# A change to a kernel

A Trainium2 kernel in raw Bass. Each change is traced through the code before it is run; then its result is given, and at the end why.

## The inputs

From the reference program:

~~~python
kernel_name = 'mk_vit_tower_cls_d1_tok_img1024_r4_7347ae'
~~~

The reference program's inputs, by name, type and shape:

~~~text
x: float32 [16, 3, 112, 112]
cls_tok: float32 [1, 1, 256]
L0_tok_W: float32 [256, 768]
L0_attn_Wq: float32 [256, 256]
L0_attn_bq: float32 [256]
L0_attn_Wk: float32 [256, 256]
L0_attn_bk: float32 [256]
L0_attn_Wv: float32 [256, 256]
L0_attn_bv: float32 [256]
L0_attn_Wo: float32 [256, 256]
L0_attn_bo: float32 [256]
L0_ffn_gate_w: float32 [16, 256]
L0_ffn_w_gate: float32 [16, 256, 128]
L0_ffn_w_up: float32 [16, 256, 128]
L0_ffn_w_down: float32 [16, 128, 256]
L0_ffn_ws_gate: float32 [256, 128]
L0_ffn_ws_up: float32 [256, 128]
L0_ffn_ws_down: float32 [128, 256]
~~~

## The kernel

This version passes the check below. Parts that the changes do not touch are left out, as marked.

~~~python
from contextlib import ExitStack
import concourse.bass as bass
from concourse import mybir
F32 = mybir.dt.float32
BF16 = mybir.dt.bfloat16
ALU = mybir.AluOpType
ACT = mybir.ActivationFunctionType
AX = mybir.AxisListType
P = 128
BATCH = 16
SEQ = 50
DIM = 256
KD = DIM // P
HEADS = 16
HD = DIM // HEADS
TILES = BATCH // 2
TT = 2 * SEQ
SECOND = 64
ROWS = SECOND + SEQ
TOKENS = BATCH * SEQ
PATCH_IN = 768
KP = PATCH_IN // P
KH = KP // 2
WARM = 12
IDLE = 4
EXPERTS = 16
NEXP = EXPERTS + 1
FF = 128
WEXP = KD * 2 * FF + DIM
PAIRS = HEADS // 2
GROUPS = P // (2 * HD)
VCOL = 2 * HD + 2
VHALF = PAIRS * (HD + 1)
HALF_TILES = TILES // 2
HALF = HALF_TILES * TT
EPS = 1e-5
LN_COUNT = DIM
SLOTS = P
EXTRA = (2 * TOKENS - EXPERTS) // SLOTS
PARTS = EXPERTS + EXTRA
STEPS = -(-TOKENS // SLOTS) - 1
STRIDE = (STEPS + 1) * SLOTS
XG_ROWS = EXPERTS * STRIDE + SLOTS
FILL = 14
FIRST_FILL = 10
RANK = 288
LOOK = 3
WEIGHTS_BY = (5, 6, 5)
COUNT_COLS = TT + P + EXPERTS
MARK = 16384
CHUNK_COLS = EXPERTS * STEPS + EXPERTS + 1
XBUF = 8
YBUF = 4
XROW = DIM + 1
NOWHERE = 4.0 * TOKENS
BY_ACT = TILES - 2
BY_PE = (1, 3, 5, 7)
BY_DVE = (0, 2, 4, 6)
EVEN = 96
LAST_WARM = 32
I32 = mybir.dt.int32
U32 = mybir.dt.uint32
SWAP = [(i // HD) * HD + (i + HD // 2) % HD for i in range(32)]
def vit_block(nc, x_patches, w_patch, cls_rows, w_q, w_k, w_v, w_o, biases, bo_row,
              w_experts, w_route, c_rope, c_ident, c_mask, c_spread, c_kmask,
              c_iota, c_count, c_chunk, c_target, xg, yt, out):
    with ExitStack() as ctx:
        def sb(name, shape, dt=F32):
            return ctx.enter_context(nc.sbuf_tensor(name, shape, dt))
        def spare_of(tensor, first, width):
            return tensor[:, :, :].rearrange("p t d -> p (t d)")[:, first:first + width]
        def sem(name):
            return ctx.enter_context(nc.semaphore(name))
        bank = [ctx.enter_context(nc.psum_tensor(f"bank{i}", [P, 512], F32)) for i in range(4)]
        score_ps = ctx.enter_context(nc.psum_tensor("score_ps", [P, GROUPS, 512], F32))
# ... lines 76 to 82 left out
        bo = sb("bo", [TT, DIM])
# ... lines 84 to 87 left out
        mask_f = sb("mask_f", [ROWS, 4 * SEQ])
        spread_f = sb("spread_f", [ROWS, ROWS])
        mask = sb("mask", [ROWS, 4 * SEQ], BF16)
        spread = sb("spread", [ROWS, ROWS], BF16)
# ... lines 92 to 95 left out
        hb = sb("hb", [TT, TILES, DIM])
# ... lines 97 to 145 left out
        through = sb("through", [TT, EXPERTS])
# ... lines 147 to 162 left out
        warm_ready = sem("warm_ready")
        small_in = sem("small_in")
        cls_in = sem("cls_in")
        ident_in = sem("ident_in")
        wqk_in = sem("wqk_in")
        wvo_in = sem("wvo_in")
        vbd_cleared = sem("vbd_cleared")
# ... lines 170 to 174 left out
        h_ready = sem("h_ready")
        hb_ready = sem("hb_ready")
# ... lines 177 to 183 left out
        hlnQ_ready = sem("hlnQ_ready")
        proj_done = sem("proj_done")
        qb_ready = sem("qb_ready")
# ... lines 187 to 189 left out
        v_done = sem("v_done")
        v_ready = sem("v_ready")
        mask_ready = sem("mask_ready")
# ... lines 193 to 214 left out
        zero_ready = sem("zero_ready")
        xg_filled = sem("xg_filled")
# ... lines 217 to 249 left out
        def wait_rows(engine, t):
            if t < BY_ACT:
                engine.wait_ge(row_act, t + 1)
            else:
                engine.wait_ge(row_dve, t - BY_ACT + 1)
        def shared_ps(half, o):
            return (score_ps[:, 0, :], score_ps[:, 3, :], bank[0], bank[1])[2 * half + o]
        def filling(first, end):
            block = zero.rearrange("p (o d) -> p o d", o=1).to_broadcast([P, (end - first) // (P * FILL), FILL * XROW])
            return xg[first:end, :].rearrange("(p n r) d -> p n (r d)", p=P, r=FILL), block
        def wait_back(engine, t):
            engine.wait_ge(back_in[t], 16)
            engine.wait_ge(back_rest, 16)
        by_token = yt.rearrange("(t p i) d -> p t i d", t=TILES, i=2)
        def sum_ps(n):
            return (bank[2], bank[3], score_ps[:, 3, :], bank[1])[n][0:TT, 0:DIM]
        def project_ps(j):
            return score_ps[:, j % 2, :] if j <= HALF_TILES else bank[3][:, :]
        def values_ps(t):
            return score_ps[0:TT, 2 + t % 2, 0:DIM] if t < TILES - 2 else bank[2][0:TT, 0:DIM]
        def tile_scores():
            return score_ps[0:ROWS, :, 0:4 * SEQ].rearrange("p g (s k) -> p g s k", k=SEQ)
        @block.sync
        def _(sp):
            sp.dma_start(xp[:, 0, 0:KH * TT], x_patches[:, 0, 0:KH * TT]).then_inc(x0_in[0], 16)
            sp.dma_start(wp[:, KH:KP, :], w_patch[:, KH:KP, :]).then_inc(wp_in[1], 16)
            for t in range(1, TILES):
                sp.dma_start(xp[:, t, :], x_patches[:, t, :]).then_inc(x_in[t], 16)
            sp.dma_start(wq[:, :, :], w_q).then_inc(wqk_in, 16)
            sp.dma_start(wk[:, :, :], w_k).then_inc(wqk_in, 16)
            sp.dma_start(bias[:, :], biases).then_inc(small_in, 16)
            sp.dma_start(bo[:, :], bo_row.partition_broadcast(TT)).then_inc(small_in, 16)
            sp.dma_start(wroute[:, :, :], w_route).then_inc(small_in, 16)
            sp.dma_start(rope[:, :, :], c_rope).then_inc(small_in, 16)
            sp.dma_start(mask_f[:, :], c_mask).then_inc(small_in, 16)
            sp.dma_start(spread_f[:, :], c_spread).then_inc(small_in, 16)
            sp.dma_start(kmask[:, :], c_kmask).then_inc(small_in, 16)
            sp.dma_start(iota[:, :], c_iota).then_inc(small_in, 16)
            sp.dma_start(wv[:, :, :], w_v).then_inc(wvo_in, 16)
            sp.dma_start(wo[:, :, :], w_o).then_inc(wvo_in, 16)
# ... lines 290 to 313 left out
            def load_rows(n):
                if n >= XBUF:
                    sp.wait_ge(xT_done, n - XBUF + 1)
                    sp.wait_ge(goal_ready, n - XBUF + 1)
                first = n * STRIDE if n < EXPERTS else first_row[n - EXPERTS]
                sp.dma_start(xrows[:, n % XBUF, :], xg[bass.ds(first, SLOTS), :]).then_inc(x_rows_in[n % XBUF], 16)
# ... lines 320 to 336 left out
        def _(pool):
# ... lines 338 to 343 left out
            def inverse_deviation(n):
                if n == 0:
                    pool.wait_ge(power_ready, 2)
                pool.wait_ge(mv_ready, n + 1)
                nc.gpsimd.tensor_scalar(ve[:, n:n + 1], mv[:, n, 1:2], EPS, None, ALU.add).then_inc(ve_ready, 1)
                pool.wait_ge(ve_ready, n + 1)
                nc.gpsimd.tensor_tensor(rstd[:, n:n + 1], ve[:, n:n + 1], power[:, :], ALU.pow).then_inc(rstd_ready, 1)
            def times_cosine(j):
                pool.wait_ge(qb_ready, j + 1)
                cos = rope[:, 0:1, :].to_broadcast([P, HALF // SEQ, SEQ])
                nc.gpsimd.tensor_tensor(qc[:, j % 2, :].rearrange("p (b s) -> p b s", s=SEQ),
                                        qb[:, j % 2, :].rearrange("p (b s) -> p b s", s=SEQ),
                                        cos, ALU.mult).then_inc(qc_ready, 1)
            for n in range(TILES - 1):
                inverse_deviation(n)
            pool.wait_ge(small_in, 16 * 8)
            times_cosine(0)
            times_cosine(1)
            inverse_deviation(TILES - 1)
            for j in range(2, 5):
                times_cosine(j)
            pool.wait_ge(h_ready, TILES)
            for t in range(TILES):
                if t % 3 == 0 and t > 0:
                    times_cosine(4 + t // 3)
                nc.gpsimd.tensor_tensor(hb[:, t, :], h[:, t, :], bo[:, :], ALU.add).then_inc(hb_ready, 1)
            times_cosine(7)
            pool.wait_ge(count_in, 32)
            nc.gpsimd.tensor_copy(count[:, :], count_f[:, :]).then_inc(count_ready, 1)
            pool.wait_ge(target_in, 16)
            pool.wait_ge(v_in[0], 64)
            nc.gpsimd.tensor_copy(hlnA[:, :, DIM], target[:, 0, :]).then_inc(tagged, 1)
            nc.gpsimd.tensor_copy(hlnB[:, :, DIM], target[:, 1, :]).then_inc(tagged, 1)
            def rows_to_slots(t):
                if t == 0:
                    pool.wait_ge(tagged, 2)
                    pool.wait_ge(xg_filled, 48)
                pool.wait_ge(slot_ready, t + 1)
                wait_rows(pool, t)
                nc.gpsimd.indirect_dma_start(
                    out=xg[:, :], out_offset=bass.IndirectOffsetOnAxis(ap=slot[:, t, 0:1], axis=0),
                    in_=hlnA[:, t, :], in_offset=None).then_inc(scattered, 16)
            def second_to_slots(t):
                pool.wait_ge(second_in[t], 16)
                nc.gpsimd.indirect_dma_start(
                    out=xg[:, :], out_offset=bass.IndirectOffsetOnAxis(ap=slot[:, t, 1:2], axis=0),
                    in_=hlnB[:, t, :], in_offset=None).then_inc(scattered, 16)
# ... lines 391 to 413 left out
        def _(act):
# ... lines 415 to 418 left out
            def turned_rows(t):
                act.wait_ge(lnT_done, t + 1)
                nc.scalar.copy(hlnQ[:, :, t, :],
                               lnT_ps[t % 2][:, 0:KD * TT].rearrange("p (c s) -> p c s", c=KD)).then_inc(hlnQ_ready, 1)
            def biased(j):
                act.wait_ge(proj_done, j + 1)
                if j >= 2:
                    act.wait_ge(rope_done, j - 1)
                nc.scalar.activation(qb[:, j % 2, :], project_ps(j)[:, 0:HALF], ACT.Identity,
                                     bias=bias[:, (j % 4):(j % 4) + 1]).then_inc(qb_ready, 1)
            def mask_keys(j):
                half, c = j // 4, (j % 4) // 2
                act.wait_ge(rope_done, j + 1)
                for i in range(2):
                    dst = kM[:, c, i, half * HALF_TILES:(half + 1) * HALF_TILES, :].rearrange("p t s -> p (t s)")
                    nc.scalar.activation(dst, kf[:, (j // 2) % 2, :], ACT.Copy,
                                         scale=kmask[:, i:i + 1]).then_inc(kM_ready, 1)
            def value_rows(t):
                act.wait_ge(v_done, t + 1)
                if t == 0:
                    act.wait_ge(ones_ready, 1)
                nc.scalar.copy(v_rows[:, t, :, :, 0:HD],
                               values_ps(t).rearrange("p (i n d) -> p i n d", i=2, d=HD)
                               ).then_inc(v_ready, 1)
            for t in range(5):
                turned_rows(t)
                if t == 1:
                    act.wait_ge(zero_ready, 2)
                    act.dma_start(*filling(0, FIRST_FILL * STRIDE)).then_inc(xg_filled, 16)
            act.wait_ge(small_in, 16 * 8)
            biased(0)
            biased(1)
            turned_rows(5)
            biased(2)
            mask_keys(1)
            biased(3)
            value_rows(0)
            value_rows(1)
            turned_rows(6)
            value_rows(2)
            value_rows(3)
            turned_rows(7)
            biased(4)
            mask_keys(3)
            value_rows(4)
            value_rows(5)
            biased(5)
            def exponentials(t):
                act.wait_ge(shift_done, t + 1)
                if t >= 2:
                    act.wait_ge(pt_done, 2 * (t - 1))
                nc.scalar.activation(probs[:, t % 2, :], shifted[:, t % 2, :], ACT.Exp).then_inc(exp_done, 1)
            def turned_probs(t, c):
                if t >= 2 and c == 0:
                    act.wait_ge(o_done, t - 1)
                act.wait_ge(pt_done, 2 * t + c + 1)
                nc.scalar.copy(probsT[:, t % 2, c * GROUPS:(c + 1) * GROUPS, :],
                               bank[c][0:TT, 0:GROUPS * ROWS].rearrange("p (n q) -> p n q", n=GROUPS)).then_inc(ptev, 1)
            def turned_outs(t):
                act.wait_ge(ot_done, t + 1)
                for c in range(KD):
                    src = bank[3][:, c * P:(c + 1) * P].rearrange("p (b s) -> p b s", b=2)[:, :, 0:SEQ]
                    nc.scalar.activation(attnT[:, c, t, :].rearrange("p (b s) -> p b s", b=2), src, ACT.Identity,
                                         bias=bias[:, 4 + c:5 + c]).then_inc(attnT_ready, 1)
            def normal_rows(t):
                act.wait_ge(offset_ready, t + 1)
                nc.scalar.activation(hlnA[:, t, 0:DIM], h[:, t, :], ACT.Identity, bias=shiftm[:, t:t + 1],
                                     scale=rstd[:, TILES + t:TILES + t + 1]).then_inc(row_act, 1)
            def turned_normals(t):
                act.wait_ge(lnT_done, TILES + t + 1)
                nc.scalar.copy(hlnT[:, :, t, :],
                               bank[1][:, 0:KD * TT].rearrange("p (c s) -> p c s", c=KD)).then_inc(hlnT_ready, 1)
            def gate_exponentials(t):
                act.wait_ge(gate_done, t + 1)
                if t == 0:
                    act.wait_ge(power_ready, 2)
                nc.scalar.activation(ge[:, t, :], bank[3][0:TT, 0:EXPERTS], ACT.Exp, scale=-1.0).then_inc(gexp_ready, 1)
                act.wait_ge(gexp_ready, t + 1)
                nc.scalar.activation(gs[:, t, :], ge[:, t, :], ACT.Identity, bias=minus[:, :], scale=-1.0).then_inc(gs_ready, 1)
            exponentials(0)
            value_rows(6)
            for t in range(TILES - 1):
                if t >= 4:
                    gate_exponentials(t - 4)
                turned_probs(t, 0)
                turned_probs(t, 1)
                if t == 0:
                    mask_keys(5)
                    value_rows(7)
                    biased(6)
                if t == 1:
                    biased(7)
                if t >= 2:
                    turned_outs(t - 2)
                if t == 2:
                    mask_keys(7)
                if t >= 3:
                    normal_rows(t - 3)
                exponentials(t + 1)
                if t >= 3:
                    turned_normals(t - 3)
            turned_probs(7, 0)
            gate_exponentials(3)
            turned_outs(5)
# ... lines 523 to 539 left out
            def rows_over(n):
                act.wait_ge(xT_done, n + 1)
                if n >= 3:
                    act.wait_ge(gu_done, n - 2)
                nc.scalar.copy(xT[:, n % 3, :, :],
                               bank[2 + n % 2][:, 0:KD * SLOTS].rearrange("p (c s) -> p c s", c=KD)).then_inc(xT_ready, 1)
            def gate_silu(n):
                act.wait_ge(gu_done, n + 1)
                if n >= 2:
                    act.wait_ge(act_ready, n - 1)
                nc.scalar.activation(sg[:, n % 2, :], bank[n % 2][:, 0:FF], ACT.Silu).then_inc(silu_ready, 1)
            def acts_over(n):
                act.wait_ge(actT_done, n - EXPERTS + 1)
                act.wait_ge(y_done, n - 2)
                nc.scalar.copy(actT[:, n % 3, :], score_ps[:, 2, 0:SLOTS]).then_inc(actT_ready, 1)
            def weight_diagonals(n):
                if n == 0:
                    act.wait_ge(weights_ready, 1)
                for i in range(2):
                    nc.scalar.activation(diag[:, 2 * n + i, :], ident[0:TT, 0:TT], ACT.Copy,
                                         scale=top[:, 4 + i, BY_PE[n]:BY_PE[n] + 1]).then_inc(diag_ready, 1)
# ... lines 561 to 578 left out
        def _(dve):
            steps = [0]
            def in_order(instruction):
                steps[0] += 1
                instruction.then_inc(dve_step, 1)
                dve.wait_ge(dve_step, steps[0])
            def statistics(n, rows):
                in_order(nc.vector.bn_stats(stats[:, :], rows))
                nc.vector.bn_aggr(mv[:, n, :], stats[:, :]).then_inc(mv_ready, 1)
            def normalise(n, t):
                dve.wait_ge(rstd_ready, n + 1)
                if n >= 2:
                    dve.wait_ge(lnT_done, n - 1)
                nc.vector.tensor_scalar(hln[:, t % 2, :], h[:, t, :], mv[:, n, 0:1], rstd[:, n:n + 1],
                                        ALU.subtract, ALU.mult).then_inc(hln_ready, 1)
# ... lines 594 to 596 left out
            def embedded(t):
                dve.wait_ge(tok_done, t + 1)
                nc.vector.tensor_tensor(h[:, t, :], bank[t % 2][0:TT, 0:DIM], cls[:, :], ALU.add).then_inc(h_ready, 1)
                dve.wait_ge(h_ready, t + 1)
                statistics(t, h[:, t, :])
            def rotate(j):
                half, c, keys = j // 4, (j % 4) // 2, j % 2
                dve.wait_ge(qb_ready, j + 1)
                in_order(nc.vector.stream_shuffle(qs[:, j % 2, :], qb[:, j % 2, :], SWAP))
                sine = rope[:, 1:2, :].to_broadcast([P, HALF // SEQ, SEQ])
                in_order(nc.vector.tensor_tensor(qr[:, j % 2, :].rearrange("p (b s) -> p b s", s=SEQ),
                                                 qs[:, j % 2, :].rearrange("p (b s) -> p b s", s=SEQ),
                                                 sine, ALU.mult))
                dve.wait_ge(qc_ready, j + 1)
                if keys:
                    if j >= 4:
                        dve.wait_ge(kM_ready, 2 * (j // 2 - 1))
                    dst = kf[:, (j // 2) % 2, :]
                else:
                    dst = qT[:, c, half * HALF_TILES:(half + 1) * HALF_TILES, :].rearrange("p t s -> p (t s)")
                nc.vector.tensor_tensor(dst, qc[:, j % 2, :], qr[:, j % 2, :], ALU.add).then_inc(rope_done, 1)
            for t in range(TILES - 1):
                embedded(t)
                if t >= 1:
                    normalise(t - 1, t - 1)
            dve.wait_ge(small_in, 16 * 8)
            nc.vector.tensor_copy(mask[:, :], mask_f[:, :]).then_inc(mask_ready, 1)
            nc.vector.tensor_copy(spread[:, :], spread_f[:, :]).then_inc(mask_ready, 1)
            rotate(0)
            rotate(1)
            embedded(TILES - 1)
            normalise(TILES - 2, TILES - 2)
            rotate(2)
            normalise(TILES - 1, TILES - 1)
            rotate(3)
            rotate(4)
            def shift(t):
                dve.wait_ge(s_done, t + 1)
                in_order(nc.vector.tensor_reduce(mx[:, :].rearrange("p (g s) -> p g s", g=GROUPS), tile_scores(),
                                                 AX.X, ALU.max))
                if t >= 2:
                    dve.wait_ge(exp_done, t - 1)
                nc.vector.tensor_tensor(
                    shifted[:, t % 2, :].rearrange("p (g s k) -> p g s k", g=GROUPS, k=SEQ), tile_scores(),
                    mx[:, :].rearrange("p (g s o) -> p g s o", g=GROUPS, o=1).to_broadcast([ROWS, GROUPS, 4, SEQ]),
                    ALU.subtract).then_inc(shift_done, 1)
            def normalised_outs(t):
                dve.wait_ge(o_done, t + 1)
                outs = bank[2][0:ROWS, 0:PAIRS * VCOL].rearrange("p (n i v) -> p n i v", n=PAIRS, i=2)
                in_order(nc.vector.reciprocal(rinv[:, :].rearrange("p (n i) -> p n i", i=2), outs[:, :, :, HD]))
                if t >= 2:
                    dve.wait_ge(ot_done, t - 1)
                nc.vector.tensor_tensor(
                    attn[:, t % 2, :].rearrange("p (n i d) -> p n i d", i=2, d=HD),
                    outs[:, :, :, 0:HD],
                    rinv[:, :].rearrange("p (n i o) -> p n i o", i=2, o=1).to_broadcast([ROWS, PAIRS, 2, HD]),
                    ALU.mult).then_inc(o_ready, 1)
            def residual(t):
                if t == 0:
                    dve.wait_ge(hb_ready, TILES)
                dve.wait_ge(wo_done, t + 1)
                nc.vector.tensor_tensor(h[:, t, :], bank[0][0:TT, 0:DIM], hb[:, t, :], ALU.add).then_inc(h2_ready, 1)
                dve.wait_ge(h2_ready, t + 1)
                statistics(TILES + t, h[:, t, :])
            def normal_rows(t):
                dve.wait_ge(rstd_ready, TILES + t + 1)
                nc.vector.tensor_scalar(hlnA[:, t, 0:DIM], h[:, t, :], mv[:, TILES + t, 0:1],
                                        rstd[:, TILES + t:TILES + t + 1], ALU.subtract, ALU.mult).then_inc(row_dve, 1)
            def select(t):
                dve.wait_ge(gs_ready, t + 1)
                in_order(nc.vector.max(best[:, t, :], gs[:, t, :]))
                in_order(nc.vector.max_index(index[:, t, :], best[:, t, :], gs[:, t, :]))
                in_order(nc.vector.tensor_tensor(one[:, :, :],
                                                 iota[:, :].rearrange("p (o e) -> p o e", o=1).to_broadcast([TT, 2, EXPERTS]),
                                                 index[:, t, 0:2].rearrange("p (i o) -> p i o", o=1).to_broadcast([TT, 2, EXPERTS]),
                                                 ALU.is_equal))
                nc.vector.tensor_tensor(chosen[:, t, :], one[:, 0, :], one[:, 1, :], ALU.add).then_inc(chosen_ready, 1)
            def slots(t):
                dve.wait_ge(rank_done, t + 1)
                nc.vector.max(slot[:, t, :], bank[2][0:TT, RANK:RANK + EXPERTS]).then_inc(slot_ready, 1)
            bounds = chunk[:, 0:EXPERTS * STEPS].rearrange("p (e c) -> p e c", e=EXPERTS)
            ones16 = chunk[:, EXPERTS * STEPS:EXPERTS * STEPS + EXPERTS]
            number = chunk[0:EXTRA, CHUNK_COLS - 1:CHUNK_COLS]
            shift(0)
            rotate(5)
            for t in range(TILES - 1):
                shift(t + 1)
                if t == 0:
                    rotate(6)
                if t >= 4:
                    select(t - 4)
                if t >= 1:
                    normalised_outs(t - 1)
                if t == 1:
                    rotate(7)
                if t >= 2:
                    residual(t - 2)
                if t >= 4:
                    slots(t - 4)
            select(3)
# ... lines 697 to 712 left out
            def shared_act(half):
                dve.wait_ge(sh_silu, half + 1)
                cols = slice(half * HALF, (half + 1) * HALF)
                nc.vector.tensor_tensor(sh_act[:, cols], sh_sg[:, cols], shared_ps(half, 1)[:, 0:HALF],
                                        ALU.mult).then_inc(sh_ready, 1)
# ... lines 718 to 764 left out
            def gated(n):
                dve.wait_ge(silu_ready, n + 1)
                if n < EXPERTS:
                    if n >= 3:
                        dve.wait_ge(y_done, n - 2)
                    dst = actT[:, n % 3, :]
                else:
                    if n >= EXPERTS + 2:
                        dve.wait_ge(actT_done, n - EXPERTS - 1)
                    dst = act_rows[:, n % 2, :]
                nc.vector.tensor_tensor(dst, sg[:, n % 2, :], bank[n % 2][:, FF:2 * FF], ALU.mult).then_inc(act_ready, 1)
# ... lines 776 to 797 left out
        def _(pe):
            def transposes(t):
                pe.wait_ge(hln_ready, t + 1)
                if t >= 2:
                    pe.wait_ge(hlnQ_ready, t - 1)
                for c in range(KD):
                    last = nc.tensor.transpose(lnT_ps[t % 2][:, c * TT:(c + 1) * TT], hln[:, t % 2, c * P:(c + 1) * P],
                                               ident[0:TT, 0:TT])
                last.then_inc(lnT_done, 1)
            pe.wait_ge(warm_ready, 1)
            def keep_busy(ps, count):
                for i in range(count):
                    nc.tensor.matmul(ps[:, :], warm[:, 0:P], warm[:, :], start=True, stop=True)
            keep_busy(bank[3], WARM)
            def patches(t):
                if t >= 1:
                    pe.wait_ge(x_in[t], 16)
                if t >= 2:
                    pe.wait_ge(h_ready, t - 1)
                for k in range(KP):
                    if t == 0 and k % KH == 0:
                        pe.wait_ge(x0_in[k // KH], 16)
                        pe.wait_ge(wp_in[k // KH], 16)
                    last = nc.tensor.matmul(bank[t % 2][0:TT, 0:DIM], xp[:, t, k * TT:(k + 1) * TT], wp[:, k, :],
                                            start=(k == 0), stop=(k == KP - 1))
                last.then_inc(tok_done, 1)
            def project(j):
                half, c, w = j // 4, (j % 4) // 2, (wq, wk)[j % 2]
                pe.wait_ge(hlnQ_ready, (half + 1) * HALF_TILES)
                if j >= 2:
                    pe.wait_ge(qb_ready, j if j > HALF_TILES + 1 else j - 1)
                for k in range(KD):
                    last = nc.tensor.matmul(project_ps(j)[:, 0:HALF], w[:, k, c * P:(c + 1) * P],
                                            hlnQ[:, k, half * HALF_TILES:(half + 1) * HALF_TILES, :],
                                            start=(k == 0), stop=(k == KD - 1))
                last.then_inc(proj_done, 1)
            def values(t):
                pe.wait_ge(hlnQ_ready, t + 1)
                if t >= 2:
                    pe.wait_ge(v_ready, t if t == TILES - 1 else t - 1)
                for k in range(KD):
                    last = nc.tensor.matmul(values_ps(t), hlnQ[:, k, t, :], wv[:, k, :],
                                            start=(k == 0), stop=(k == KD - 1))
                last.then_inc(v_done, 1)
            patches(0)
            patches(1)
# ... lines 844 to 846 left out
                transposes(t - 2)
            pe.wait_ge(wqk_in, 32)
            patches(6)
            transposes(4)
            project(0)
            project(1)
            patches(7)
            transposes(5)
            project(2)
            project(3)
            pe.wait_ge(wvo_in, 32)
            values(0)
            values(1)
            transposes(6)
            values(2)
            values(3)
            transposes(7)
            project(4)
            values(4)
            values(5)
            pe.wait_ge(mask_ready, 2)
            pe.wait_ge(qb_ready, 5)
            pe.wait_ge(v_ready, 6)
            def scores(t):
                if t % HALF_TILES == 0:
                    pe.wait_ge(rope_done, 4 * (t // HALF_TILES + 1))
                    pe.wait_ge(kM_ready, 4 * (t // HALF_TILES + 1))
                if t >= 1:
                    pe.wait_ge(shift_done, t)
                for g in range(GROUPS):
                    half = slice(SECOND * (g % 2), SECOND * (g % 2) + SEQ)
                    nc.tensor.matmul(score_ps[0:ROWS, g, 0:4 * SEQ], spread[half, :], mask[half, :],
                                     start=True, stop=False, skip_group_check=True)
                for c in range(KD):
                    for b in range(2):
                        for g in range(GROUPS):
                            rows = slice(2 * HD * g, 2 * HD * (g + 1))
                            last = nc.tensor.matmul(
                                score_ps[b * SECOND:b * SECOND + SEQ, g, c * 2 * SEQ:(c + 1) * 2 * SEQ],
                                qT[rows, c, t, b * SEQ:(b + 1) * SEQ], kM[rows, c, :, t, b * SEQ:(b + 1) * SEQ],
                                start=False, stop=True, skip_group_check=True)
                last.then_inc(s_done, 1)
            scores(0)
            project(5)
            values(6)
            def probs_turn(t, c):
                pe.wait_ge(exp_done, t + 1)
                if t >= 1:
                    pe.wait_ge(ptev, 2 * (t - 1) + c + 1)
                if t >= 3 and c == 0:
                    pe.wait_ge(h2_ready, t - 2)
                if t >= 4 and c == 1:
                    pe.wait_ge(hlnT_ready, t - 3)
                for g in range(GROUPS):
                    col = (g * KD + c) * 2 * SEQ
                    last = nc.tensor.transpose(bank[c][0:TT, g * ROWS:(g + 1) * ROWS],
                                               probs[:, t % 2, col:col + 2 * SEQ], ident[0:ROWS, 0:ROWS])
                last.then_inc(pt_done, 1)
            def weighted_values(t):
                if t >= 1:
                    pe.wait_ge(o_ready, t)
                else:
                    pe.wait_ge(v_ready, TILES)
                if t >= 4:
                    pe.wait_ge(slot_ready, t - 3)
                pe.wait_ge(ptev, 2 * t + 2)
                if t % HALF_TILES == 0:
                    pe.wait_ge(v_in[t // HALF_TILES], 64)
                for n in range(PAIRS):
                    for b in range(2):
                        width = SECOND if b == 0 else SEQ
                        last = nc.tensor.matmul(bank[2][b * SECOND:b * SECOND + width, n * VCOL:(n + 1) * VCOL],
                                                probsT[:, t % 2, n, b * SECOND:b * SECOND + width],
                                                vbd[:, 2 * t + b, :, n, :], start=True, stop=True)
                last.then_inc(o_done, 1)
            def outs_turn(t):
                pe.wait_ge(o_ready, t + 1)
                if t >= 1:
                    pe.wait_ge(attnT_ready, KD * t)
                else:
                    pe.wait_ge(qb_ready, 8)
                if t >= 2:
                    pe.wait_ge(gexp_ready, t - 1 if t < TILES - 2 else t - 2)
                for c in range(KD):
                    last = nc.tensor.transpose(bank[3][:, c * P:c * P + ROWS], attn[:, t % 2, c * P:(c + 1) * P],
                                               ident[0:ROWS, 0:ROWS])
                last.then_inc(ot_done, 1)
            def outward(t):
                if t + 2 < TILES:
                    pe.wait_ge(ptev, 2 * (t + 2) + 1)
                if t >= 1:
                    pe.wait_ge(h2_ready, t)
                if t < 2:
                    keep_busy(bank[0], IDLE)
                pe.wait_ge(attnT_ready, KD * (t + 1))
                for k in range(KD):
                    last = nc.tensor.matmul(bank[0][0:TT, 0:DIM], attnT[:, k, t, :], wo[:, k, :],
                                            start=(k == 0), stop=(k == KD - 1))
                last.then_inc(wo_done, 1)
            def normals_turn(t):
                wait_rows(pe, t)
                if t + 3 < TILES:
                    pe.wait_ge(ptev, 2 * (t + 3) + 2)
                if t >= 1:
                    pe.wait_ge(hlnT_ready, t)
                for c in range(KD):
                    last = nc.tensor.transpose(bank[1][:, c * TT:(c + 1) * TT], hlnA[:, t, c * P:(c + 1) * P],
                                               ident[0:TT, 0:TT])
                last.then_inc(lnT_done, 1)
            def gate(t):
                pe.wait_ge(hlnT_ready, t + 1)
                pe.wait_ge(attnT_ready, KD * min(t + (2 if t < HALF_TILES else 3), TILES))
                if t >= 1:
                    pe.wait_ge(gexp_ready, t)
                for k in range(KD):
                    last = nc.tensor.matmul(bank[3][0:TT, 0:EXPERTS], hlnT[:, k, t, :],
                                            wroute[:, k, :], start=(k == 0), stop=(k == KD - 1))
                last.then_inc(gate_done, 1)
# ... lines 965 to 980 left out
            def rank(t):
                pe.wait_ge(o_ready, min(t + 4, TILES))
                if t == 0:
                    pe.wait_ge(count_ready, 1)
                else:
                    pe.wait_ge(slot_ready, t)
                pe.wait_ge(chosen_ready, t + 1)
                dst = bank[2][0:TT, RANK:RANK + EXPERTS]
                nc.tensor.matmul(dst, before, chosen[:, t, :], start=True, stop=False)
                for d in range(t):
                    nc.tensor.matmul(dst, ones[:, 0:TT], chosen[:, d, :], start=False, stop=False)
                nc.tensor.matmul(dst, ones[0:2, 0:TT], base, start=False, stop=True).then_inc(rank_done, 1)
            def totals():
                for t in range(TILES):
                    last = nc.tensor.matmul(score_ps[0:TT, 2, 0:EXPERTS], ones[:, 0:TT], chosen[:, t, :],
                                            start=(t == 0), stop=(t == TILES - 1))
                last.then_inc(total_done, 1)
            def shared_down(t):
                pe.wait_ge(sh_ready, 1 + t // HALF_TILES)
                if t >= 2:
                    pe.wait_ge(sh_acc, t - 1)
                col = shared + KD * 2 * FF
                nc.tensor.matmul(score_ps[0:TT, 3 * (t % 2), 0:DIM], sh_act[:, t * TT:(t + 1) * TT],
                                 wexp[:, col:col + DIM], start=True, stop=True).then_inc(sh_y_done, 1)
            for t in range(TILES - 1):
                scores(t + 1)
                if t >= 4:
                    gate(t - 4)
                probs_turn(t, 0)
                probs_turn(t, 1)
                if t == 0:
                    values(7)
                    project(6)
                if t == 1:
                    project(7)
                if t >= 2:
                    outs_turn(t - 2)
                if t >= 1:
                    weighted_values(t - 1)
                if t >= 2:
                    outward(t - 2)
                if t >= 4:
                    rank(t - 4)
                if t >= 3:
                    normals_turn(t - 3)
            probs_turn(7, 0)
            gate(3)
            probs_turn(7, 1)
# ... lines 1029 to 1057 left out
            def rows_turn(n):
                pe.wait_ge(x_rows_in[n % XBUF], 16 * (n // XBUF + 1))
                if n >= 2:
                    pe.wait_ge(xT_ready, n - 1)
                for c in range(KD):
                    last = nc.tensor.transpose(bank[2 + n % 2][:, c * SLOTS:(c + 1) * SLOTS],
                                               xrows[:, n % XBUF, c * P:(c + 1) * P], ident[:, :])
                last.then_inc(xT_done, 1)
# ... lines 1066 to 1081 left out
            def acts_turn(n):
                pe.wait_ge(act_ready, n + 1)
                if n > EXPERTS:
                    pe.wait_ge(actT_ready, n - EXPERTS)
                nc.tensor.transpose(score_ps[:, 2, 0:SLOTS], act_rows[:, n % 2, :], ident[:, :]).then_inc(actT_done, 1)
# ... lines 1087 to 1120 left out
def laid_out(inputs):
    import numpy as np
    def f(name):
        return np.asarray(inputs[name])
    x = f("x")
    side = x.shape[2] // 16
    patches = x.reshape(BATCH, 3, side, 16, side, 16).transpose(0, 2, 4, 1, 3, 5).reshape(BATCH, SEQ - 1, PATCH_IN)
# ... lines 1128 to 1134 left out
    def projection(w):
        return w.T.reshape(KD, P, DIM).transpose(1, 0, 2)
# ... lines 1137 to 1141 left out
    both = np.concatenate([gate, up], axis=3).transpose(2, 0, 1, 3).reshape(P, NEXP, KD * 2 * FF)
# ... lines 1143 to 1148 left out
    c_rope = np.stack([np.tile(np.cos(angle).T, (P // HD, 1)), np.tile((np.sin(angle) * sign).T, (P // HD, 1))], axis=1)
# ... lines 1150 to 1152 left out
    for first in (0, SECOND):
        c_mask[first:first + SEQ] = np.tile(np.where(later, -1e30, 0.0), (1, 4))
# ... lines 1155 to 1158 left out
    c_iota = np.tile(np.arange(EXPERTS), (TT, 1))
# ... lines 1160 to 1167 left out
    c_chunk[:, 0:EXPERTS * STEPS] = np.tile(np.arange(1, STEPS + 1) * SLOTS, EXPERTS)
# ... lines 1169 to 1180 left out
def kernel(**inputs):
    import concourse.bacc as bacc
    from concourse.bass_utils import run_bass_kernel_spmd
    nc = bacc.Bacc("TRN2", target_bir_lowering=False, num_devices=1)
    arrays = laid_out(inputs)
    args = [nc.dram_tensor(n, a.shape, F32, kind="ExternalInput").ap() for n, a in arrays.items()]
    out = nc.dram_tensor("out", (TOKENS, DIM), F32, kind="ExternalOutput").ap()
    xg = nc.dram_tensor("xg", (XG_ROWS, XROW), F32).ap()
    yt = nc.dram_tensor("yt", (2 * TOKENS, DIM), F32).ap()
    vit_block(nc, *args, xg, yt, out)
    result = run_bass_kernel_spmd(nc, [arrays], core_ids=[0])
    return result.results[0]["out"].reshape(BATCH, SEQ, DIM)
~~~

## The check

Each version is built for the chip and then run in the instruction-level simulator with its race detector on. The run must end, and the outputs must be finite and agree with the reference within bounds. A version can fail by a data race, a semaphore race, a deadlock, NaN or inf, wrong values, a read of memory that it has not written, or a refusal by the build. The simulator fills memory that was never written with NaN and refuses most reads of bytes that still belong to an earlier tile.

## Change 1, to the kernel above

~~~diff
--- before.py
+++ after.py
@@ -22,7 +22,6 @@
 KP = PATCH_IN // P
 KH = KP // 2
 WARM = 12
-IDLE = 4
 EXPERTS = 16
 NEXP = EXPERTS + 1
 FF = 128
@@ -163,6 +162,7 @@
         warm_ready = sem("warm_ready")
         small_in = sem("small_in")
         cls_in = sem("cls_in")
+        bo_in = sem("bo_in")
         ident_in = sem("ident_in")
         wqk_in = sem("wqk_in")
         wvo_in = sem("wvo_in")
@@ -264,9 +264,9 @@
         def sum_ps(n):
             return (bank[2], bank[3], score_ps[:, 3, :], bank[1])[n][0:TT, 0:DIM]
         def project_ps(j):
-            return score_ps[:, j % 2, :] if j <= HALF_TILES else bank[3][:, :]
+            return score_ps[:, j % 2, :] if j < HALF_TILES else bank[3][:, :]
         def values_ps(t):
-            return score_ps[0:TT, 2 + t % 2, 0:DIM] if t < TILES - 2 else bank[2][0:TT, 0:DIM]
+            return score_ps[0:TT, 2 + t % 2, 0:DIM] if t < HALF_TILES else bank[2][0:TT, (t % 2) * DIM:(t % 2 + 1) * DIM]
         def tile_scores():
             return score_ps[0:ROWS, :, 0:4 * SEQ].rearrange("p g (s k) -> p g s k", k=SEQ)
         @block.sync
@@ -275,10 +275,11 @@
             sp.dma_start(wp[:, KH:KP, :], w_patch[:, KH:KP, :]).then_inc(wp_in[1], 16)
             for t in range(1, TILES):
                 sp.dma_start(xp[:, t, :], x_patches[:, t, :]).then_inc(x_in[t], 16)
+                if t == 3:
+                    sp.dma_start(bo[:, :], bo_row.partition_broadcast(TT)).then_inc(bo_in, 16)
             sp.dma_start(wq[:, :, :], w_q).then_inc(wqk_in, 16)
             sp.dma_start(wk[:, :, :], w_k).then_inc(wqk_in, 16)
             sp.dma_start(bias[:, :], biases).then_inc(small_in, 16)
-            sp.dma_start(bo[:, :], bo_row.partition_broadcast(TT)).then_inc(small_in, 16)
             sp.dma_start(wroute[:, :, :], w_route).then_inc(small_in, 16)
             sp.dma_start(rope[:, :, :], c_rope).then_inc(small_in, 16)
             sp.dma_start(mask_f[:, :], c_mask).then_inc(small_in, 16)
@@ -354,24 +355,34 @@
                 nc.gpsimd.tensor_tensor(qc[:, j % 2, :].rearrange("p (b s) -> p b s", s=SEQ),
                                         qb[:, j % 2, :].rearrange("p (b s) -> p b s", s=SEQ),
                                         cos, ALU.mult).then_inc(qc_ready, 1)
-            for n in range(TILES - 1):
-                inverse_deviation(n)
-            pool.wait_ge(small_in, 16 * 8)
+            def with_bias(t):
+                if t == 0:
+                    pool.wait_ge(bo_in, 16)
+                pool.wait_ge(h_ready, t + 1)
+                nc.gpsimd.tensor_tensor(hb[:, t, :], h[:, t, :], bo[:, :], ALU.add).then_inc(hb_ready, 1)
+            inverse_deviation(0)
+            for t in range(5):
+                inverse_deviation(t + 1)
+                with_bias(t)
+            pool.wait_ge(small_in, 16 * 7)
             times_cosine(0)
+            inverse_deviation(6)
+            with_bias(5)
+            inverse_deviation(7)
             times_cosine(1)
-            inverse_deviation(TILES - 1)
-            for j in range(2, 5):
-                times_cosine(j)
-            pool.wait_ge(h_ready, TILES)
-            for t in range(TILES):
-                if t % 3 == 0 and t > 0:
-                    times_cosine(4 + t // 3)
-                nc.gpsimd.tensor_tensor(hb[:, t, :], h[:, t, :], bo[:, :], ALU.add).then_inc(hb_ready, 1)
+            times_cosine(2)
+            with_bias(6)
+            times_cosine(3)
+            times_cosine(4)
+            times_cosine(5)
+            with_bias(7)
+            times_cosine(6)
             times_cosine(7)
             pool.wait_ge(count_in, 32)
             nc.gpsimd.tensor_copy(count[:, :], count_f[:, :]).then_inc(count_ready, 1)
             pool.wait_ge(target_in, 16)
             pool.wait_ge(v_in[0], 64)
+            pool.wait_ge(v_done, TILES)
             nc.gpsimd.tensor_copy(hlnA[:, :, DIM], target[:, 0, :]).then_inc(tagged, 1)
             nc.gpsimd.tensor_copy(hlnB[:, :, DIM], target[:, 1, :]).then_inc(tagged, 1)
             def rows_to_slots(t):
@@ -440,29 +451,32 @@
                 nc.scalar.copy(v_rows[:, t, :, :, 0:HD],
                                values_ps(t).rearrange("p (i n d) -> p i n d", i=2, d=HD)
                                ).then_inc(v_ready, 1)
-            for t in range(5):
-                turned_rows(t)
-                if t == 1:
-                    act.wait_ge(zero_ready, 2)
-                    act.dma_start(*filling(0, FIRST_FILL * STRIDE)).then_inc(xg_filled, 16)
-            act.wait_ge(small_in, 16 * 8)
+            turned_rows(0)
+            turned_rows(1)
+            act.wait_ge(zero_ready, 2)
+            act.dma_start(*filling(0, FIRST_FILL * STRIDE)).then_inc(xg_filled, 16)
+            turned_rows(2)
+            act.wait_ge(small_in, 16 * 7)
+            nc.scalar.copy(mask[:, :], mask_f[:, :]).then_inc(mask_ready, 1)
+            nc.scalar.copy(spread[:, :], spread_f[:, :]).then_inc(mask_ready, 1)
+            turned_rows(3)
             biased(0)
+            turned_rows(4)
+            turned_rows(5)
             biased(1)
-            turned_rows(5)
             biased(2)
+            value_rows(0)
+            turned_rows(6)
+            value_rows(1)
+            turned_rows(7)
+            biased(3)
             mask_keys(1)
-            biased(3)
-            value_rows(0)
-            value_rows(1)
-            turned_rows(6)
             value_rows(2)
-            value_rows(3)
-            turned_rows(7)
             biased(4)
             mask_keys(3)
-            value_rows(4)
-            value_rows(5)
+            value_rows(3)
             biased(5)
+            biased(6)
             def exponentials(t):
                 act.wait_ge(shift_done, t + 1)
                 if t >= 2:
@@ -496,27 +510,32 @@
                 act.wait_ge(gexp_ready, t + 1)
                 nc.scalar.activation(gs[:, t, :], ge[:, t, :], ACT.Identity, bias=minus[:, :], scale=-1.0).then_inc(gs_ready, 1)
             exponentials(0)
+            value_rows(4)
+            mask_keys(5)
+            turned_probs(0, 0)
+            value_rows(5)
+            biased(7)
+            exponentials(1)
             value_rows(6)
-            for t in range(TILES - 1):
+            value_rows(7)
+            turned_probs(0, 1)
+            exponentials(2)
+            turned_probs(1, 0)
+            turned_probs(1, 1)
+            turned_outs(0)
+            turned_probs(2, 0)
+            mask_keys(7)
+            exponentials(3)
+            turned_probs(2, 1)
+            for t in range(3, TILES - 1):
                 if t >= 4:
                     gate_exponentials(t - 4)
                 turned_probs(t, 0)
                 turned_probs(t, 1)
-                if t == 0:
-                    mask_keys(5)
-                    value_rows(7)
-                    biased(6)
-                if t == 1:
-                    biased(7)
-                if t >= 2:
-                    turned_outs(t - 2)
-                if t == 2:
-                    mask_keys(7)
-                if t >= 3:
-                    normal_rows(t - 3)
+                turned_outs(t - 2)
+                normal_rows(t - 3)
                 exponentials(t + 1)
-                if t >= 3:
-                    turned_normals(t - 3)
+                turned_normals(t - 3)
             turned_probs(7, 0)
             gate_exponentials(3)
             turned_outs(5)
@@ -599,14 +618,16 @@
                 nc.vector.tensor_tensor(h[:, t, :], bank[t % 2][0:TT, 0:DIM], cls[:, :], ALU.add).then_inc(h_ready, 1)
                 dve.wait_ge(h_ready, t + 1)
                 statistics(t, h[:, t, :])
-            def rotate(j):
-                half, c, keys = j // 4, (j % 4) // 2, j % 2
+            def swapped(j):
                 dve.wait_ge(qb_ready, j + 1)
                 in_order(nc.vector.stream_shuffle(qs[:, j % 2, :], qb[:, j % 2, :], SWAP))
+            def times_sine(j):
                 sine = rope[:, 1:2, :].to_broadcast([P, HALF // SEQ, SEQ])
                 in_order(nc.vector.tensor_tensor(qr[:, j % 2, :].rearrange("p (b s) -> p b s", s=SEQ),
                                                  qs[:, j % 2, :].rearrange("p (b s) -> p b s", s=SEQ),
                                                  sine, ALU.mult))
+            def rotated(j):
+                half, c, keys = j // 4, (j % 4) // 2, j % 2
                 dve.wait_ge(qc_ready, j + 1)
                 if keys:
                     if j >= 4:
@@ -615,21 +636,26 @@
                 else:
                     dst = qT[:, c, half * HALF_TILES:(half + 1) * HALF_TILES, :].rearrange("p t s -> p (t s)")
                 nc.vector.tensor_tensor(dst, qc[:, j % 2, :], qr[:, j % 2, :], ALU.add).then_inc(rope_done, 1)
+            def rotate(j):
+                swapped(j)
+                times_sine(j)
+                rotated(j)
             for t in range(TILES - 1):
                 embedded(t)
                 if t >= 1:
                     normalise(t - 1, t - 1)
-            dve.wait_ge(small_in, 16 * 8)
-            nc.vector.tensor_copy(mask[:, :], mask_f[:, :]).then_inc(mask_ready, 1)
-            nc.vector.tensor_copy(spread[:, :], spread_f[:, :]).then_inc(mask_ready, 1)
+            dve.wait_ge(small_in, 16 * 7)
             rotate(0)
-            rotate(1)
             embedded(TILES - 1)
             normalise(TILES - 2, TILES - 2)
+            swapped(1)
+            times_sine(1)
+            normalise(TILES - 1, TILES - 1)
+            rotated(1)
             rotate(2)
-            normalise(TILES - 1, TILES - 1)
             rotate(3)
             rotate(4)
+            swapped(5)
             def shift(t):
                 dve.wait_ge(s_done, t + 1)
                 in_order(nc.vector.tensor_reduce(mx[:, :].rearrange("p (g s) -> p g s", g=GROUPS), tile_scores(),
@@ -652,8 +678,7 @@
                     rinv[:, :].rearrange("p (n i o) -> p n i o", i=2, o=1).to_broadcast([ROWS, PAIRS, 2, HD]),
                     ALU.mult).then_inc(o_ready, 1)
             def residual(t):
-                if t == 0:
-                    dve.wait_ge(hb_ready, TILES)
+                dve.wait_ge(hb_ready, t + 1)
                 dve.wait_ge(wo_done, t + 1)
                 nc.vector.tensor_tensor(h[:, t, :], bank[0][0:TT, 0:DIM], hb[:, t, :], ALU.add).then_inc(h2_ready, 1)
                 dve.wait_ge(h2_ready, t + 1)
@@ -678,19 +703,26 @@
             ones16 = chunk[:, EXPERTS * STEPS:EXPERTS * STEPS + EXPERTS]
             number = chunk[0:EXTRA, CHUNK_COLS - 1:CHUNK_COLS]
             shift(0)
-            rotate(5)
-            for t in range(TILES - 1):
+            times_sine(5)
+            rotated(5)
+            shift(1)
+            swapped(6)
+            times_sine(6)
+            shift(2)
+            swapped(7)
+            rotated(6)
+            times_sine(7)
+            normalised_outs(0)
+            rotated(7)
+            shift(3)
+            normalised_outs(1)
+            residual(0)
+            for t in range(3, TILES - 1):
                 shift(t + 1)
-                if t == 0:
-                    rotate(6)
                 if t >= 4:
                     select(t - 4)
-                if t >= 1:
-                    normalised_outs(t - 1)
-                if t == 1:
-                    rotate(7)
-                if t >= 2:
-                    residual(t - 2)
+                normalised_outs(t - 1)
+                residual(t - 2)
                 if t >= 4:
                     slots(t - 4)
             select(3)
@@ -824,8 +856,10 @@
             def project(j):
                 half, c, w = j // 4, (j % 4) // 2, (wq, wk)[j % 2]
                 pe.wait_ge(hlnQ_ready, (half + 1) * HALF_TILES)
-                if j >= 2:
-                    pe.wait_ge(qb_ready, j if j > HALF_TILES + 1 else j - 1)
+                if j > HALF_TILES:
+                    pe.wait_ge(qb_ready, j)
+                elif 2 <= j < HALF_TILES:
+                    pe.wait_ge(qb_ready, j - 1)
                 for k in range(KD):
                     last = nc.tensor.matmul(project_ps(j)[:, 0:HALF], w[:, k, c * P:(c + 1) * P],
                                             hlnQ[:, k, half * HALF_TILES:(half + 1) * HALF_TILES, :],
@@ -833,8 +867,8 @@
                 last.then_inc(proj_done, 1)
             def values(t):
                 pe.wait_ge(hlnQ_ready, t + 1)
-                if t >= 2:
-                    pe.wait_ge(v_ready, t if t == TILES - 1 else t - 1)
+                if t % HALF_TILES >= 2:
+                    pe.wait_ge(v_ready, t - 1)
                 for k in range(KD):
                     last = nc.tensor.matmul(values_ps(t), hlnQ[:, k, t, :], wv[:, k, :],
                                             start=(k == 0), stop=(k == KD - 1))
@@ -847,26 +881,25 @@
                 transposes(t - 2)
             pe.wait_ge(wqk_in, 32)
             patches(6)
+            project(0)
+            patches(7)
             transposes(4)
-            project(0)
+            transposes(5)
             project(1)
-            patches(7)
-            transposes(5)
             project(2)
-            project(3)
             pe.wait_ge(wvo_in, 32)
             values(0)
+            transposes(6)
             values(1)
-            transposes(6)
+            transposes(7)
+            project(3)
             values(2)
+            project(4)
             values(3)
-            transposes(7)
-            project(4)
-            values(4)
-            values(5)
+            project(5)
             pe.wait_ge(mask_ready, 2)
-            pe.wait_ge(qb_ready, 5)
-            pe.wait_ge(v_ready, 6)
+            pe.wait_ge(qb_ready, 4)
+            pe.wait_ge(v_ready, 4)
             def scores(t):
                 if t % HALF_TILES == 0:
                     pe.wait_ge(rope_done, 4 * (t // HALF_TILES + 1))
@@ -887,8 +920,10 @@
                                 start=False, stop=True, skip_group_check=True)
                 last.then_inc(s_done, 1)
             scores(0)
-            project(5)
-            values(6)
+            values(4)
+            project(6)
+            scores(1)
+            values(5)
             def probs_turn(t, c):
                 pe.wait_ge(exp_done, t + 1)
                 if t >= 1:
@@ -936,8 +971,6 @@
                     pe.wait_ge(ptev, 2 * (t + 2) + 1)
                 if t >= 1:
                     pe.wait_ge(h2_ready, t)
-                if t < 2:
-                    keep_busy(bank[0], IDLE)
                 pe.wait_ge(attnT_ready, KD * (t + 1))
                 for k in range(KD):
                     last = nc.tensor.matmul(bank[0][0:TT, 0:DIM], attnT[:, k, t, :], wo[:, k, :],
@@ -1002,27 +1035,33 @@
                 col = shared + KD * 2 * FF
                 nc.tensor.matmul(score_ps[0:TT, 3 * (t % 2), 0:DIM], sh_act[:, t * TT:(t + 1) * TT],
                                  wexp[:, col:col + DIM], start=True, stop=True).then_inc(sh_y_done, 1)
-            for t in range(TILES - 1):
+            probs_turn(0, 0)
+            project(7)
+            scores(2)
+            values(6)
+            values(7)
+            probs_turn(0, 1)
+            probs_turn(1, 0)
+            scores(3)
+            weighted_values(0)
+            probs_turn(1, 1)
+            probs_turn(2, 0)
+            outs_turn(0)
+            weighted_values(1)
+            probs_turn(2, 1)
+            outward(0)
+            for t in range(3, TILES - 1):
                 scores(t + 1)
                 if t >= 4:
                     gate(t - 4)
                 probs_turn(t, 0)
                 probs_turn(t, 1)
-                if t == 0:
-                    values(7)
-                    project(6)
-                if t == 1:
-                    project(7)
-                if t >= 2:
-                    outs_turn(t - 2)
-                if t >= 1:
-                    weighted_values(t - 1)
-                if t >= 2:
-                    outward(t - 2)
+                outs_turn(t - 2)
+                weighted_values(t - 1)
+                outward(t - 2)
                 if t >= 4:
                     rank(t - 4)
-                if t >= 3:
-                    normals_turn(t - 3)
+                normals_turn(t - 3)
             probs_turn(7, 0)
             gate(3)
             probs_turn(7, 1)
~~~

### Trace

1. Hunks in order.
   - `IDLE` goes, and with it `keep_busy(bank[0], IDLE)`.
   - A semaphore `bo_in` is added. The `bo` load moves up and leaves `small_in`.
   - `project_ps` puts j>=4 in bank[3]. `values_ps` puts t>=4 in bank[2], columns 0:256 for even t and 256:512 for odd t.
   - Pool: `with_bias` interleaves the `hb` writes, `small_in` drops to 16*7, and a `v_done` wait precedes the tags.
   - ACT makes the `mask`/`spread` copies, and its sequence is rearranged.
   - DVE: `rotate` is split in three, with a new sequence. `residual` waits per tile.
   - PE: new waits in `project` and `values`, new waits before `scores(0)`, and a new sequence with the first loop trips unrolled.

2. `small_in`: loads left on it are bias, wroute, rope, mask_f, spread_f, kmask and iota. That is 7, so 112 means all have landed, and the three visible waits ask for 16*7. `bo_in` has one load and one wait of 16, before `with_bias(0)`. `hb[:, t, :]` reads `h[:, t, :]` after `h_ready >= t+1`. The overwrite in `residual(t)` waits `hb_ready >= t+1`, and Pool issues tiles in order 0..7. Closed. Which buffers `spare_of` carves up is in left-out lines, so an alias of `hb` is not judged.

3. `mask` and `spread` on ACT: fp32 SBUF to bf16 SBUF is a legal copy, after `small_in`. PE waits `mask_ready >= 2` before `scores(0)`. Closed.

4. Banks of `project`. Four `bank` tensors plus the four banks of `score_ps` fill PSUM, so `lnT_ps` must alias some of them. Could project(4) overwrite turned rows in bank[3]? It waits `hlnQ_ready >= (1+1)*4 = 8`, so every turned read is over. project(5), (6), (7) wait `qb_ready` 5, 6, 7, each meaning the previous `biased` has read bank[3]. project(2) and (3) wait 1 and 2 for score_ps 0 and 1. `outs_turn(0)` waits `qb_ready` 8. Closed.

5. scores(0) takes all four score banks. It needs biased 0..3 (`qb_ready` 4) and value_rows 0..3 (`v_ready` 4); both waits are there. values(2), (3) wait `v_ready` 1, 2. Closed.

6. Is there a deadlock? Early part: project(0) needs `hlnQ_ready` 4. turned_rows(3) needs transposes(3), issued earlier. patches(7) then feeds embedded(7), which follows rotate(0); rotate(0) needs biased(0) and times_cosine(0), and Pool reaches that after mv_ready 6. biased(1) needs project(1), behind transposes(5), which needs normalise(5), already past on DVE. normalise(7) needs inverse_deviation(7), behind with_bias(5), and embedded(7). No cycle.

7. Middle: biased(6) on ACT precedes exponentials(0). It needs project(6), which on PE follows scores(0) and values(4) and waits `qb_ready` 6 from biased(5). scores(0) needs `rope_done` 4 and `kM_ready` 4 from mask_keys(1) and (3), both before biased(5). rope_done 5 comes from rotate(4). exponentials(0) needs shift(0), which precedes rotated(5). biased(7) needs project(7), after probs_turn(0,0), which needs exp_done 1. values(6) needs `v_ready` 5 and values(7) needs 6, and value_rows(5) precedes the ACT wait for either. mask_keys(7) needs rope_done 8 through normalised_outs(0), which needs weighted_values(0), which needs `ptev` 2. That was sent earlier. scores(4) then finds `kM_ready` 8. No cycle through the start of the loop at t=3.

8. Reused SBUF halves: biased(j) waits rope_done j-1, so qb[j%2] and qc[j%2] are free. kf[0] for j=5 waits kM_ready 2 and kf[1] for j=7 waits 4. swapped(7) writes qs[1] while rotated(6) reads qr[0]. probsT for t=2 waits o_done 1. exponentials(2) waits pt_done 2. Closed.

9. bank[2] in `values`. values(4) writes columns 0:256; values(5) writes 256:512 of the same 2 KiB bank, on the same 100 partitions. ACT's value_rows(4) reads columns 0:256. Does a line order value_rows(4) before values(5)? The new wait is `if t % HALF_TILES >= 2`; 5 % 4 = 1, so there is none on `v_ready`. Apart from `hlnQ_ready`, already met in project(4), PE has between values(4) and values(5) waited only `qb_ready` 6 in project(6) and `shift_done` 1 in scores(1). ACT's order is biased(5), biased(6), exponentials(0), value_rows(4), so neither wait implies value_rows(4). The reverse order is absent too: value_rows(4) waits `v_done` 5, which values(4) alone gives.

10. Can they meet in time? Both sides are released by `shift_done` 1. PE runs scores(1): 4 matmuls of 200 columns and 16 of 100, about 1 µs when warm. ACT runs an exponential of 800 elements, near 0.8 to 0.9 µs, then reads 256 elements. values(5) lands close to or inside that read.

11. Do disjoint columns excuse it? By the Trainium skill's PSUM page, a TensorE write and a ScalarE read on one bank and quadrant at the same time raise `PSUM_COLLISION`, disjoint columns included, and the reader gets wrong data. The kernel elsewhere orders disjoint columns of this bank: rank at columns 288:304 waits `o_ready`, and weighted_values at 0:272 waits `slot_ready`.

12. The pattern repeats. values(6) waits `v_ready` 5, covering value_rows(4) but not value_rows(5), which reads the other half. values(7) waits 6, leaving value_rows(6) reading columns 0:256 unordered with its write. The `start` flags do no harm, since each group is issued whole before the next.

13. Weighing: waits and counts otherwise close, and no deadlock appears. The first fault met is values(5) writing bank[2] while value_rows(4) may read it. It is a PSUM bank conflict that nothing orders, so a race report is the forecast. The remaining doubt is whether the detector works by bank or only by bytes; by bytes alone, the halves would be clean.

Verdict before the run: it fails with a data race (chance of passing: 30 in 100).

### Result

The version failed with a data race.

~~~text
PsumBankConflict: PSUM bank conflict (core 0): PE WRITE(bank2) and the earlier Activation READ(bank2) both use PSUM bank 2, partitions 0-31, and nothing orders them: the earlier instruction is Activation instruction #32 and engine PE is only synchronized with Activation instructions through #29.
Prior Instruction I-762 : ACT TensorCopy wait:S[v_done]>=5 out=[dt.float32@early_set+2688:[[3776, 100], [17, 16], [1, 16]]] in=[dt.float32@bank2_set:[[512, 100], [1, 256]]]  update:S[v_ready]++1
Current Instruction I-2024 :  PE Matmult wait:S[hlnQ_ready]>=6 out=[dt.float32@bank2_set+256:[[512, 100], [1, 256]]] in=[dt.float32@weights_set+2560:[[3072, 128], [1, 256]], dt.float32@early_set+500:[[3776, 128], [1, 100]]] start_tensor_calc=True stop_tensor_calc=False tile_size=(128, 128) tile_position=(0, 0) 
~~~

## Trying a fix

Step 9 found it. The PE write at `bank2_set+256` is `values(5)`; Activation instruction #32, waiting `v_done` 5, is `value_rows(4)`, while PE is synchronized only through #29. Step 12's pairs, `values(6)` and `values(7)` against the preceding `value_rows`, have the same gap.

~~~diff
--- before.py
+++ after.py
@@ -868,5 +868,7 @@
             def values(t):
                 pe.wait_ge(hlnQ_ready, t + 1)
-                if t % HALF_TILES >= 2:
+                if t > HALF_TILES:
+                    pe.wait_ge(v_ready, t)
+                elif 2 <= t < HALF_TILES:
                     pe.wait_ge(v_ready, t - 1)
                 for k in range(KD):
~~~

`values(5)`, `values(6)` and `values(7)` now wait `v_ready` 5, 6 and 7, so each follows the previous tile's read of bank 2. No cycle appears: `value_rows(4)` needs `scores(0)` and `values(4)`; `value_rows(5)` needs `probs_turn(0, 0)` and `values(5)`; `value_rows(6)` needs `project(7)`, `scores(1)` and `values(6)`, all issued before the respective wait. Aliases or waits in left-out lines may still hide a second fault. Chance of passing: 84 in 100.

The patched version passed the check.

The run confirms that waits of 5, 6 and 7 on `v_ready` clear the reported conflict and expose no further fault in the simulator; the patched version was not run on a chip. The patch cures the fault without excess order: each wait covers just the preceding tile's read. It gives up overlap between a write to one half of `bank[2]` and a read of the other. `values_ps` is another place to mend, by parting the banks, if the other users of the bank taken are ordered too.

## Why change 1 failed

The deciding rule, on the Trainium skill's PSUM page and in the message, is that two engines using one bank and quadrant must be ordered, even on disjoint columns.

The earlier kernel kept values(5) in a `score_ps` bank. It made values(7), which shares `bank[2]` with values(6), wait `v_ready` 7.

On a chip an overlap would raise `PSUM_COLLISION` and spoil the read; nothing prevents it, though the timing was not run.

The trace in hindsight. Step 9 decided it, with the exact pair that the message names; step 11 gave the bank rule.

Recounted: 16 matmuls of 100 columns and an 800-element exponential in step 10, 272 columns for weighted_values, and the failing version's `v_ready` 5 and 6 for values(6) and values(7) all hold. The timing in step 10 is an estimate, not run.

The result settles step 13's doubt: the detector works by bank. Step 12's further races, value_rows(5) against values(6) and value_rows(6) against values(7), are absent from the patched version: `v_ready` 6 orders the first and `v_ready` 7 the second.

Step 2 left `spare_of` aliases open, and step 4 inferred the `lnT_ps` aliasing from the count of banks, since its definition is in left-out lines.

To carry over. When a change packs two matmul outputs into column halves of one PSUM bank, check that each matmul is ordered, one way or the other, against the other half's reader on another engine wherever they share a quadrant, because the conflict is by bank and quadrant and not by column.
